# A change to a kernel

A Trainium2 kernel in Tile for eight cores. Each change is traced through the code before it is run; then its result is given, and at the end why.

## The inputs

From the reference program:

~~~python
kernel_name = 'mk_flamingo_gated_d1_seqx_r4_93889f'
~~~

The reference program's inputs, by name, type and shape, before any split over the cores:

~~~text
x: bfloat16 [32, 112, 256]
ctx_512: bfloat16 [32, 375, 128]
g_xattn: bfloat16 [1]
g_ffn: bfloat16 [1]
L0_xattn_Wq: bfloat16 [256, 1024]
L0_xattn_Wk: bfloat16 [128, 1024]
L0_xattn_Wv: bfloat16 [128, 1024]
L0_xattn_Wo: bfloat16 [1024, 256]
L0_xattn_bo: bfloat16 [256]
L0_ffn_router_w: bfloat16 [256, 14]
L0_ffn_rms_w: bfloat16 [14, 256]
L0_ffn_w1: bfloat16 [14, 256, 512]
L0_ffn_w2: bfloat16 [14, 512, 256]
L0_ffn_rms_w_s: bfloat16 [2, 256]
L0_ffn_w1_s: bfloat16 [2, 256, 512]
L0_ffn_w2_s: bfloat16 [2, 512, 256]
~~~

## The kernel

This version passes the check below.

~~~python
import concourse.tile as tile
import concourse.bass as bass
from concourse import mybir
from concourse.masks import make_identity
BF = mybir.dt.bfloat16
F32 = mybir.dt.float32
I32 = mybir.dt.int32
AF = mybir.ActivationFunctionType
ALU = mybir.AluOpType
AX = mybir.AxisListType
ET = mybir.EngineType
PSUM = bass.MemoryType.PSUM
NB, NT, D = 4, 112, 256
NTOK = NB * NT
NM, KV = 375, 128
MC = 125
NH, HD = 16, 64
NE, NR, HID = 16, 14, 512
CAP = 128
NBLK = -(-NTOK // CAP)
SL = 2 * NTOK
BLK = 128
NK = SL // BLK
LN_EPS, RMS_EPS, GATE_EPS = 1e-5, 1.1920929e-07, 1e-9
AXES = ("core_a", "core_b", "hbm")
def input_shard_spec():
    return {"x": (AXES, None, None), "ctx_512": (AXES, None, None)}
def kernel(tc, ins, outs):
    nc = tc.nc
    V, A, G, T, SP = nc.vector, nc.scalar, nc.gpsimd, nc.tensor, nc.sync
    out = outs[0]
    with tc.tile_pool(name="const", bufs=1) as cp, tc.tile_pool(name="work", bufs=2) as wp, \
            tc.tile_pool(name="pj", bufs=2, space=PSUM) as pj, \
            tc.manual_schedule(engines={ET.PE, ET.DVE, ET.Activation, ET.Pool}):
        apc = tc.tile_pool(name="att", bufs=1)
        ap = apc.__enter__()
        xt = cp.tile([NT, NB, D], BF, name="xt")
        ct = ap.tile([MC, NB, 3, KV], BF, name="ct")
        wk = ap.tile([128, 1024], BF, name="wk")
        wv = ap.tile([128, 1024], BF, name="wv")
        wq = ap.tile([128, 2, 1024], BF, name="wq")
        gx = cp.tile([128, 2], BF, name="gx")
        bo = cp.tile([128, D], BF, name="bo")
        rtw = cp.tile([128, 2, NR], BF, name="rtw")
        rws = cp.tile([NE, D], BF, name="rws")
        wo = cp.tile([128, 8, D], BF, name="wo")
        w1 = cp.tile([128, NE, 2, HID], BF, name="w1")
        w2 = cp.tile([128, NE, 4, D], BF, name="w2")
        cx = ins["ctx_512"][:, :, :].rearrange("b (p c) d -> p b c d", c=3)
        A.dma_start(out=xt[:], in_=ins["x"][:, :, :].rearrange("b n d -> n b d"))
        SP.dma_start(out=wk[:], in_=ins["L0_xattn_Wk"][:, :])
        A.dma_start(out=ct[:, 0:2], in_=cx[:, 0:2])
        SP.dma_start(out=wv[:], in_=ins["L0_xattn_Wv"][:, :])
        A.dma_start(out=ct[:, 2:4], in_=cx[:, 2:4])
        SP.dma_start(out=wq[:], in_=ins["L0_xattn_Wq"][:, :].rearrange("(k p) f -> p k f", p=128))
        SP.dma_start(out=gx[:, 0:1], in_=ins["g_xattn"][:].rearrange("(a b) -> a b", a=1).to_broadcast([128, 1]))
        SP.dma_start(out=gx[:, 1:2], in_=ins["g_ffn"][:].rearrange("(a b) -> a b", a=1).to_broadcast([128, 1]))
        SP.dma_start(out=bo[:], in_=ins["L0_xattn_bo"][:].rearrange("(a b) -> a b", a=1).to_broadcast([128, D]))
        SP.dma_start(out=rtw[:], in_=ins["L0_ffn_router_w"][:, :].rearrange("(k p) e -> p k e", p=128))
        SP.dma_start(out=rws[0:NR], in_=ins["L0_ffn_rms_w"][:, :])
        SP.dma_start(out=rws[NR:NE], in_=ins["L0_ffn_rms_w_s"][:, :])
        SP.dma_start(out=wo[:], in_=ins["L0_xattn_Wo"][:, :].rearrange("(k p) f -> p k f", p=128))
        for e in [14, 15] + list(range(NR)):
            s1 = ins["L0_ffn_w1"][e] if e < NR else ins["L0_ffn_w1_s"][e - NR]
            s2 = ins["L0_ffn_w2"][e] if e < NR else ins["L0_ffn_w2_s"][e - NR]
            SP.dma_start(out=w1[:, e], in_=s1.rearrange("(k p) f -> p k f", p=128))
            SP.dma_start(out=w2[:, e], in_=s2.rearrange("(k p) f -> p k f", p=128))
        cold = ap.tile([128, 128], BF, name="cold")
        V.memset(cold[:], 0.0)
        ident = cp.tile([128, 128], BF, name="ident")
        make_identity(nc, ident[:])
        A.preload_act_table_set("natural_log_exp_and_others")
        ones = cp.tile([128, 128], BF, name="ones")
        G.memset(ones[:], 1.0)
        mhalf = cp.tile([128, NB], F32, name="mhalf")
        G.memset(mhalf[:], -0.5)
        tg = cp.tile([128, 2], F32, name="tg")
        rwf = cp.tile([128, 2, NE], F32, name="rwf")
        load = {"A": 0.0, "V": 0.0}
        def evac(out_, in_, n):
            ca, cv = 0.05 + n * 0.833e-3, 0.07 + n * 1.04e-3
            if load["A"] + ca <= load["V"] + cv:
                load["A"] += ca
                A.copy(out_, in_)
            else:
                load["V"] += cv
                V.tensor_copy(out_, in_)
        xT = ap.tile([128, 2, NTOK], BF, name="xT")
        cT = ap.tile([128, NB * NM], BF, name="cT")
        QT = ap.tile([128, 8, NTOK], BF, name="QT")
        wkT = ap.tile([128, 8, 128], BF, name="wkT")
        QK = ap.tile([128, 2, 8, NTOK], BF, name="QK")
        VT = [ap.tile([MC, 3, NH * HD], BF, name="VT%d" % b) for b in range(NB)]
        xb = cp.tile([NT, NB, D], F32, name="xb")
        x1 = cp.tile([NT, NB, D], F32, name="x1")
        xr = cp.tile([NT, NB, D], BF, name="xr")
        xrT = cp.tile([128, 2, NTOK], BF, name="xrT")
        inv2 = cp.tile([NT, NB], F32, name="inv2")
        oh = cp.tile([NT, NB, 2, NR], BF, name="oh")
        gt = cp.tile([NT, NB, 2, NR], BF, name="gt")
        mask = cp.tile([NT, NB, NR], BF, name="mask")
        gsum = cp.tile([NT, NR], BF, name="gsum")
        gate = cp.tile([NT, NB, 2], F32, name="gate")
        lg = cp.tile([NT, NB, NR], F32, name="lg")
        ex = cp.tile([NT, NB, NR], F32, name="ex")
        m8 = cp.tile([NT, NB, 8], F32, name="m8")
        pos = cp.tile([NT, NB, 2], F32, name="pos")
        off = cp.tile([1, 16], F32, name="off")
        offi = cp.tile([1, 16], I32, name="offi")
        P = cp.tile([NT, NB, SL], BF, name="P")
        PG = cp.tile([NT, NB, SL], BF, name="PG")
        hsh = cp.tile([128, 2, 4, NTOK], BF, name="hsh")
        hs = {e: hsh[:, e - 14] for e in (14, 15)}
        key = cp.tile([1, 2, 32], F32, name="key")
        mvx = cp.tile([NT, NB, 2], F32, name="mvx")
        rsx = cp.tile([NT, NB], F32, name="rsx")
        mv2 = cp.tile([NT, NB, 2], F32, name="mv2")
        big = cp.tile([128, 4 * NT], F32, name="big")
        ok = cp.tile([128, 1], BF, name="ok")
        ci = cp.tile([1, 4], I32, name="ci")
        cw = cp.tile([1, 4], F32, name="cw")
        cf = cp.tile([1, 16], F32, name="cf")
        over = cp.tile([1, NBLK, NR], F32, name="over")
        step = cp.tile([1, NBLK, NR], F32, name="step")
        OT, hj = [None] * NB, []
        def mm(out_, lhsT, rhs, start, stop):
            m = lhsT.shape[-1]
            for r in (slice(0, 64), slice(64, m)):
                T.matmul(out_[r], lhsT[:, r], rhs, start=start, stop=stop, skip_group_check=True)
        def pjt(shape, dt, name):
            return pj.tile(shape, dt, name=name, tag="pj")
        with tc.tile_pool(name="p1", bufs=6, space=PSUM) as p1:
            def p1t(shape, dt, name):
                return p1.tile(shape, dt, name=name, tag="p1")
            def ctx_t(b, eng):
                pt = p1t([128, 3, 128], BF, "ptc")
                for c in range(3):
                    T.transpose(pt[:, c, 0:MC], ct[:, b, c, :], ident[:MC, :MC])
                o = cT[:, b * NM:(b + 1) * NM].rearrange("p (c m) -> p c m", c=3)
                if eng is A:
                    A.copy(o, pt[:, :, 0:MC])
                else:
                    V.tensor_copy(o, pt[:, :, 0:MC])
            def proj_q(j):
                pq = p1t([128, 512], F32, "pq")
                for k in range(2):
                    T.matmul(pq[:, 0:NTOK], wq[:, k, j * 128:(j + 1) * 128], xT[:, k, :], start=(k == 0), stop=(k == 1))
                evac(QT[:, j, :], pq[:, 0:NTOK], NTOK)
            def wk_t(i):
                pt = p1t([128, 4, 128], BF, "ptk")
                for j in range(4):
                    T.transpose(pt[:, j, :], wk[:, (i * 4 + j) * 128:(i * 4 + j + 1) * 128], ident[:])
                evac(wkT[:, i * 4:(i + 1) * 4, :], pt[:], 512)
            def proj_qk(j):
                pq = [p1t([128, 512], F32, "pqk") for o in range(2)]
                for o in range(2):
                    r = slice(o * 64, o * 64 + 64)
                    T.matmul(pq[o][:, 0:NTOK], wkT[r, j, :], QT[r, j, :], start=True, stop=True)
                for o in range(2):
                    evac(QK[:, o, j, :], pq[o][:, 0:NTOK], NTOK)
            def proj_v(b, c, g, p1t=p1t, copy=None):
                pv = p1t([128, 512], F32, "pv")
                (mm if copy else T.matmul)(pv[:MC, :], cT[:, b * NM + c * MC: b * NM + (c + 1) * MC],
                                           wv[:, g * 512:(g + 1) * 512], start=True, stop=True)
                (copy or (lambda o, i: evac(o, i, 512)))(VT[b][:, c, g * 512:(g + 1) * 512], pv[:MC, :])
            def x_t(b, xn):
                pt = p1t([128, 2, NT], BF, "ptx")
                for k in range(2):
                    T.transpose(pt[:, k, :], xn[:, k * 128:(k + 1) * 128], ident[:NT, :NT])
                evac(xT[:, :, b * NT:(b + 1) * NT], pt[:], 2 * NT)
            def warm_up(n):
                pw = p1t([128, 64], F32, "pw")
                for i in range(n):
                    T.matmul(pw[:], cold[:], cold[:, 0:64], start=True, stop=True)
            load["V"] += 0.3
            vs = [(b, c, g) for b in range(NB) for c in range(3) for g in range(2)]
            for b in range(NB):
                st = wp.tile([NT, 6], F32, name="st", bufs=4)
                V.bn_stats(out=st[:], in_=xt[:, b, :])
                V.bn_aggr(out=mvx[:, b, :], in_=st[:])
            G.tensor_scalar_add(rsx[:], mvx[:, :, 1], LN_EPS)
            G.tensor_tensor(rsx[:], rsx[:], mhalf[:NT], op=ALU.pow)
            load["V"] += 2.6
            warm_up(44)
            wk_t(0)
            wk_t(1)
            warm_up(16)
            ctx_t(0, A)
            ctx_t(1, A)
            load["A"] += 0.7
            for v in vs[0:5]:
                proj_v(*v)
            xns = []
            for b in range(NB):
                xn = wp.tile([NT, D], BF, name="xn", bufs=4)
                V.tensor_scalar(xn[:], xt[:, b, :], mvx[:, b, 0:1], rsx[:, b:b + 1], op0=ALU.subtract, op1=ALU.mult)
                xns.append(xn)
            load["V"] += 1.0
            for v in vs[5:9]:
                proj_v(*v)
            for b in range(NB):
                x_t(b, xns[b])
            ctx_t(2, A)
            ctx_t(3, V)
            load["A"] += 0.4
            load["V"] += 0.4
            for v in vs[9:12]:
                proj_v(*v)
            for j in range(8):
                proj_q(j)
                if j:
                    proj_qk(j - 1)
            proj_qk(7)
        euler = cp.tile([NT, NR], F32, name="euler")
        G.memset(euler[:], 2.718281828459045)
        tri = cp.tile([NT, NT], BF, name="tri")
        G.memset(tri[:], 1.0)
        G.affine_select(out=tri[:], in_=tri[:], compare_op=ALU.is_gt, fill=0.0, base=0,
                        pattern=[[1, NT]], channel_multiplier=-1)
        ioti = ap.tile([NT, SL], I32, name="ioti")
        G.iota(ioti[:], pattern=[[1, SL]], base=0, channel_multiplier=0)
        iot = cp.tile([NT, SL], mybir.dt.float16, name="iot")
        G.tensor_copy(iot[:], ioti[:])
        ioe = cp.tile([NT, NR], F32, name="ioe")
        G.tensor_copy(ioe[:], ioti[:, 0:NR])
        G.memset(big[:], 0.0)
        G.memset(cw[:], 0.0)
        G.memset(cf[:], -1e6)
        G.memset(off[:], 0.0)
        G.memset(key[:], -1e6)
        for n in range(NBLK):
            G.memset(step[:, n, :], float(n * CAP))
        A.activation(tg[:], gx[:], AF.Exp, scale=2.0)
        V.tensor_scalar(tg[:], tg[:], 1.0, None, op0=ALU.add)
        V.reciprocal(tg[:], tg[:])
        V.tensor_scalar(tg[:], tg[:], -2.0, 1.0, op0=ALU.mult, op1=ALU.add)
        bog = wp.tile([NT, D], F32, name="bog", bufs=1)
        G.tensor_scalar(bog[:], bo[:NT, :], tg[:NT, 0:1], None, op0=ALU.mult)
        for b in range(NB):
            G.tensor_tensor(xb[:, b, :], bog[:], xt[:, b, :], op=ALU.add)
        def out_proj(b):
            py = pjt([128, 512], F32, "py")
            for j in range(8):
                mm(py[:NT, 0:D], OT[b][:, j, :], wo[:, j, :], start=(j == 0), stop=(j == 7))
            V.scalar_tensor_tensor(out=x1[:, b, :], in0=py[:NT, 0:D], scalar=tg[:NT, 0:1], in1=xb[:, b, :],
                                   op0=ALU.mult, op1=ALU.add)
            st = wp.tile([NT, 6], F32, name="st", bufs=4)
            V.bn_stats(out=st[:], in_=x1[:, b, :])
            V.bn_aggr(out=mv2[:, b, :], in_=st[:])
            s = wp.tile([NT, 1], F32, name="s2")
            G.tensor_scalar(s[:], mv2[:, b, 1:2], 1.0 + RMS_EPS, RMS_EPS * LN_EPS, op0=ALU.mult, op1=ALU.add)
            G.tensor_tensor(s[:], s[:], mhalf[:NT, 0:1], op=ALU.pow)
            r = wp.tile([NT, 1], F32, name="r2")
            G.tensor_scalar_add(r[:], mv2[:, b, 1:2], LN_EPS)
            G.tensor_tensor(r[:], r[:], s[:], op=ALU.mult)
            G.tensor_tensor(r[:], r[:], s[:], op=ALU.mult)
            G.tensor_tensor(inv2[:, b:b + 1], r[:], mhalf[:NT, 0:1], op=ALU.pow)
            load["V"] += 0.8
            return s
        def norm2(b, s):
            V.tensor_scalar(xr[:, b, :], x1[:, b, :], mv2[:, b, 0:1], s[:], op0=ALU.subtract, op1=ALU.mult)
            load["V"] += 0.4
        def xr_t(b):
            ptr = pjt([128, 2, NT], BF, "ptr")
            for k in range(2):
                for r in (0, 64):
                    T.transpose(ptr[r:r + 64, k, :], xr[:, b, k * 128 + r:k * 128 + r + 64], ident[:NT, :NT])
            V.tensor_copy(xrT[:, :, b * NT:(b + 1) * NT], ptr[:])
            load["V"] += 0.3
        def choose(lgb, mb, ohb, gtb, maskb):
            ix = wp.tile([NT, 8], mybir.dt.uint32, name="ix")
            ixf = wp.tile([NT, 2], F32, name="ixf")
            V.max_index(out=ix[:], in_max=mb, in_values=lgb)
            V.tensor_copy(ixf[:], ix[:, 0:2])
            i0, i1 = ioe[:].unsqueeze(1).to_broadcast([NT, 2, NR]), ixf[:].unsqueeze(2).to_broadcast([NT, 2, NR])
            V.tensor_tensor(ohb, i0, i1, op=ALU.is_equal)
            V.tensor_tensor(gtb, i0, i1, op=ALU.is_gt)
            V.tensor_tensor(maskb, ohb[:, 0, :], ohb[:, 1, :], op=ALU.add)
        def route(b):
            pl = pjt([NT, NR], F32, "pl")
            for k in range(2):
                mm(pl[:], xrT[:, k, b * NT:(b + 1) * NT], rtw[:, k, :], start=(k == 0), stop=(k == 1))
            V.tensor_copy(lg[:, b, :], pl[:])
            V.max(out=m8[:, b, :], in_=lg[:, b, :])
            choose(lg[:, b, :], m8[:, b, :], oh[:, b], gt[:, b], mask[:, b, :])
            load["V"] += 0.6
        def place():
            with nc.allow_low_precision("small whole numbers"):
                V.tensor_reduce(out=gsum[:], in_=gt[:].rearrange("p b j e -> p e (b j)"), axis=AX.X, op=ALU.add)
            pp = pjt([NT, NB, NR], F32, "pp")
            T.matmul(pp[:], tri[:], mask[:], start=True, stop=False, skip_group_check=True)
            for c in range(NB - 1):
                T.matmul(pp[:, c + 1:, :], ones[:NT, :NT], mask[:, c, :].unsqueeze(1).to_broadcast([NT, NB - 1 - c, NR]),
                         start=False, stop=False, skip_group_check=True)
            T.matmul(pp[:], ones[:NT, :NT], gsum[:].unsqueeze(1).to_broadcast([NT, NB, NR]),
                     start=False, stop=True, skip_group_check=True)
            pm = wp.tile([NT, NB, 2, NR], F32, name="pm", bufs=1)
            V.tensor_tensor(pm[:], oh[:], pp[:].unsqueeze(2).to_broadcast([NT, NB, 2, NR]), op=ALU.mult)
            V.tensor_reduce(out=pos[:], in_=pm[:], axis=AX.X, op=ALU.add)
            return pp
        def offsets(pp):
            V.tensor_scalar(off[:, 0:NR], pp[0:1, 0, :], 0.0, float(SL), op0=ALU.max, op1=ALU.min)
            V.tensor_copy(offi[:, 0:NR], off[:, 0:NR])
        def onehot(b, out_, gated, half=None):
            if half != 1:
                hj[:] = [wp.tile([NT, SL], BF, name="h%d" % j, bufs=2) for j in range(2)]
            h = hj
            for j in range(2) if half != 1 else ():
                if gated:
                    V.tensor_scalar(h[j][:], iot[:], pos[:, b, j:j + 1], gate[:, b, j:j + 1], op0=ALU.is_equal,
                                    op1=ALU.mult)
                else:
                    V.tensor_scalar(h[j][:], iot[:], pos[:, b, j:j + 1], None, op0=ALU.is_equal)
            if half != 0:
                V.tensor_tensor(out_[:, b, :], h[0][:], h[1][:], op=ALU.add)
            load["V"] += 1.2 if half is None else 0.6
        def gate_exp(b):
            G.tensor_scalar(ex[:, b, :], lg[:, b, :], m8[:, b, 0:1], inv2[:, b:b + 1], op0=ALU.subtract, op1=ALU.mult)
            G.tensor_tensor(ex[:, b, :], euler[:], ex[:, b, :], op=ALU.pow)
        def gates(exb, ohb, gateb, n):
            z = wp.tile([NT, 2, NB], F32, name="z", bufs=1)
            mk = wp.tile([NT, NB, NR], F32, name="mk", bufs=1)
            V.tensor_reduce(out=z[:, 0, 0:n], in_=exb, axis=AX.X, op=ALU.add)
            V.tensor_tensor(mk[:, 0:n], exb, ohb, op=ALU.mult)
            V.tensor_reduce(out=z[:, 1, 0:n], in_=mk[:, 0:n], axis=AX.X, op=ALU.add)
            V.scalar_tensor_tensor(out=z[:, 0, 0:n], in0=z[:, 0, 0:n], scalar=GATE_EPS, in1=z[:, 1, 0:n], op0=ALU.mult,
                                   op1=ALU.add)
            V.tensor_scalar(z[:, 0, 0:n], z[:, 0, 0:n], 1.0, None, op0=ALU.add)
            V.reciprocal(gateb[:, :, 0], z[:, 0, 0:n])
            V.tensor_tensor(gateb[:, :, 1], gateb[:, :, 0], z[:, 1, 0:n], op=ALU.mult)
        def rw_t():
            ptw = pjt([128, 2, NE], BF, "ptw")
            for k in range(2):
                T.transpose(ptw[:, k, :], rws[:, k * 128:(k + 1) * 128], ident[:NE, :NE])
            V.tensor_copy(rwf[:], ptw[:])
        def check_sums():
            t = wp.tile([128, 2], F32, name="ck", bufs=1)
            V.tensor_reduce(out=t[:, 0:1], in_=big[:], axis=AX.X, op=ALU.add)
            V.tensor_reduce(out=t[:NT, 1:2], in_=mv2[:, :, 1], axis=AX.X, op=ALU.add)
            V.scalar_tensor_tensor(out=t[:NT, 0:1], in0=t[:NT, 1:2], scalar=1e-5, in1=t[:NT, 0:1],
                                   op0=ALU.mult, op1=ALU.add)
            V.tensor_scalar(ok[:], t[:, 0:1], 1e25, None, op0=ALU.is_le)
        def check():
            pc = pjt([128, 16], F32, "pc")
            T.matmul(pc[:, 0:1], ones[:], ok[:], start=True, stop=True)
            V.tensor_tensor(cf[:, 0:NR - 1], off[:, 1:NR], off[:, 0:NR - 1], op=ALU.subtract)
            V.tensor_scalar(cf[:, NR - 1:NR], off[:, NR - 1:NR], -1.0, float(SL), op0=ALU.mult, op1=ALU.add)
            V.tensor_scalar(cf[:, 0:NR], cf[:, 0:NR], -float(CAP), None, op0=ALU.add)
            V.tensor_tensor(over[:], cf[:, 0:NR].unsqueeze(1).to_broadcast([1, NBLK, NR]), step[:], op=ALU.is_gt)
            V.tensor_reduce(out=cw[:, 0:1], in_=over[:].rearrange("p a e -> p (a e)"), axis=AX.X, op=ALU.add)
            V.tensor_scalar(cw[:, 1:2], pc[0:1, 0:1], -1.0, 128.0, op0=ALU.mult, op1=ALU.add)
            V.tensor_tensor(cw[:, 2:3], cw[:, 0:1], cw[:, 1:2], op=ALU.add)
            V.tensor_copy(ci[:], cw[:])
        def scale_w1(e, eng=V):
            for k in range(2):
                if eng is A:
                    A.mul(w1[:, e, k, :], w1[:, e, k, :], rwf[:, k, e:e + 1])
                else:
                    eng.tensor_scalar(w1[:, e, k, :], w1[:, e, k, :], rwf[:, k, e:e + 1], None, op0=ALU.mult)
            if eng is V:
                load["V"] += 0.7
        def shared_up(e, b, tag="h"):
            ph = pft(tag, "ph" + tag)
            for j in range(4):
                for k in range(2):
                    T.matmul(ph[:, j * NT:(j + 1) * NT], w1[:, e, k, j * 128:(j + 1) * 128], xrT[:, k, b * NT:(b + 1) * NT],
                             start=(k == 0 and j == 0), stop=(k == 1), skip_group_check=True)
            A.activation(hs[e][:, :, b * NT:(b + 1) * NT], ph[:, 0:4 * NT].rearrange("p (j t) -> p j t", j=4), AF.Silu)
        later = {}
        def at(i, fn):
            later.setdefault(i, []).append(fn)
        U = [(b, g, c) for b in range(NB) for g in range(2) for c in range(3)]
        with tc.tile_pool(name="pa", bufs=1, space=PSUM, reuse_waits="tile") as pa:
            pt_of, po_of = {}, {}
            def scores(v, defer=False):
                u, o = divmod(v, 2)
                if u >= len(U):
                    return lambda: None
                b, g, c = U[u]
                ps = pa.tile([MC, 4, NT], F32, name="ps", bufs=3)
                mm(ps, cT[:, b * NM + c * MC:b * NM + (c + 1) * MC],
                   QK[:, o, g * 4:(g + 1) * 4, b * NT:(b + 1) * NT], True, True)
                if o == 0:
                    pt_of[u] = wp.tile([MC, 2, 4 * NT], BF, name="pt", bufs=3)
                def exps():
                    A.activation(pt_of[u][:, o, :].rearrange("p (j t) -> p j t", j=4), ps[:], AF.Exp, scale=HD ** -0.5)
                    load["A"] += 0.43
                if defer:
                    return exps
                exps()
            def values(u):
                b, g, c = U[u]
                if c == 0:
                    po_of[b, g] = (pa.tile([128, 4, NT], F32, name="po", bufs=2),
                                   pa.tile([128, 4 * NT], F32, name="pd", bufs=1))
                (po, pd), pt = po_of[b, g], pt_of.pop(u)
                def sums():
                    for o in range(2):
                        r = slice(o * 64, o * 64 + 64)
                        T.matmul(pd[r, :], ones[:MC, 0:64], pt[:, o, :], start=(c == 0), stop=(c == 2),
                                 skip_group_check=True)
                if c:
                    sums()
                for jj in range(4):
                    for o in range(2):
                        h = g * 8 + jj * 2 + o
                        r = slice(o * 64, o * 64 + 64)
                        T.matmul(po[r, jj, :], VT[b][:, c, h * HD:(h + 1) * HD], pt[:, o, jj * NT:(jj + 1) * NT],
                                 start=(c == 0 and jj == 0), stop=(c == 2), skip_group_check=True)
                if c == 0:
                    sums()
            def recip(b, g, between):
                if g == 0:
                    OT[b] = wp.tile([128, 8, NT], BF, name="OT")
                rd = wp.tile([128, 4 * NT], F32, name="rd", bufs=3)
                A.activation(rd[:], po_of[b, g][1][:], AF.Ln)
                between()
                A.activation(rd[:], rd[:], AF.Exp, scale=-1.0)
                load["A"] += 0.9
                return rd
            def normalise(b, g, rd):
                V.tensor_tensor(OT[b][:, g * 4:(g + 1) * 4, :], po_of.pop((b, g))[0][:],
                                rd[:].rearrange("p (j t) -> p j t", j=4), op=ALU.mult)
                load["V"] += 0.55
            at(3, rw_t)
            for u, v in zip((0, 1, 2, 3, 4, 5, 6, 8, 9, 11, 14, 15), vs[12:24]):
                at(u, lambda v=v: proj_v(*v, pjt, V.tensor_copy))
            for i, e in enumerate((14, 15)):
                at(5 + i, lambda e=e: scale_w1(e))
            for i, e in enumerate(range(4, 10)):
                at((10, 13, 16, 17, 21, 22)[i], lambda e=e: scale_w1(e))
            box = {}
            for v in range(3):
                scores(v)
            for u, (b, g, c) in enumerate(U):
                for fn in later.pop(u, []):
                    fn()
                scores(2 * u + 3)
                last = scores(2 * u + 4, c == 2)
                values(u)
                if c == 2:
                    rd = recip(b, g, last)
                    at(u + 1, lambda b=b, g=g, rd=rd: normalise(b, g, rd))
                    at(u + 1 + 3 * g, lambda rd=rd: G.tensor_tensor(big[:], big[:], rd[:], op=ALU.add))
                    if g == 1:
                        at(u + 2, lambda b=b: box.update({b: out_proj(b)}))
                        at(u + 3, lambda b=b: norm2(b, box[b]))
                        at(u + 5, lambda b=b: xr_t(b))
                        at(u + 7, lambda b=b: route(b))
                        if b < 2:
                            at(u + 10, lambda b=b: gate_exp(b))
        apc.__exit__(None, None, None)
        with tc.tile_pool(name="pf", bufs=1, space=PSUM, reuse_waits="tile") as pf, \
                tc.tile_pool(name="ffn", bufs=1, reuse_waits="tile") as fp:
            acc = [pf.tile([NT, 2, D], F32, name="acc%d" % i) for i in range(2)]
            def shared_down(b, es=(14, 15)):
                for e in es:
                    for j in range(4):
                        T.matmul(acc[b // 2][:, b % 2, :], hs[e][:, j, b * NT:(b + 1) * NT], w2[:, e, j, :],
                                 start=(e == 14 and j == 0 and b % 2 == 0), stop=False, skip_group_check=True)
            PT = fp.tile([BLK, NK, NTOK], BF, name="PT")
            ysb = fp.tile([BLK, NK, D], BF, name="ysb")
            XT = fp.tile([128, 2, SL + CAP], BF, name="XT")
            yT = fp.tile([128, 2, SL + CAP], BF, name="yT")
            V.memset(XT[:, :, SL:], 0.0)
            hT, pg = {}, {}
            def pft(tag, name):
                return pf.tile([128, 512], F32, name=name, tag=tag, bufs=2)
            def gather(b):
                for k in range(2):
                    for i in range(2):
                        if b == 0:
                            pg[k, i] = pjt([128, 512], F32, "pg") if k else pft("y", "pgy")
                        T.matmul(pg[k, i][:, 0:NTOK], xr[:, b, k * 128:(k + 1) * 128], P[:, b, i * NTOK:(i + 1) * NTOK],
                                 start=(b == 0), stop=(b == NB - 1))
            def gathered():
                for i in range(2):
                    for k in range(2):
                        evac(XT[:, k, i * NTOK:(i + 1) * NTOK], pg[k, i][:, 0:NTOK], NTOK)
            def up(w, o, h):
                ph = pft("h", "ph2")
                for j in range(4):
                    for k in range(2):
                        T.matmul(ph[:, j * CAP:(j + 1) * CAP], w[:, k, j * 128:(j + 1) * 128], XT[:, k, bass.ds(o, CAP)],
                                 start=(k == 0 and j == 0), stop=(k == 1), skip_group_check=True)
                A.activation(h[:], ph[:, 0:4 * CAP].rearrange("p (j c) -> p j c", j=4), AF.Silu)
            def down(w, o, h):
                py = pft("y", "pye")
                for d in range(2):
                    for j in range(4):
                        T.matmul(py[:, d * CAP:(d + 1) * CAP], w[:, j, d * 128:(d + 1) * 128], h[:, j, :],
                                 start=(d == 0 and j == 0), stop=(j == 3), skip_group_check=True)
                V.tensor_copy(yT[:, :, bass.ds(o, CAP)], py[:, 0:2 * CAP].rearrange("p (d c) -> p d c", d=2))
                load["V"] += 0.35
            def pt_t(k):
                pt = pjt([BLK, NTOK], BF, "ptt")
                for b in range(NB):
                    T.transpose(pt[:, b * NT:(b + 1) * NT], PG[:, b, k * BLK:(k + 1) * BLK], ident[:NT, :NT])
                evac(PT[:, k, :], pt[:], NTOK)
            def y_t(k, tag):
                tag = "hyp"[tag % 3]
                pt = pjt([128, 512], F32, "ptyp") if tag == "p" else pft(tag, "pty" + tag)
                pt = pt[:].bitcast(BF)[:, 0:D]
                for d in range(2):
                    T.transpose(pt[:, d * 128:(d + 1) * 128], yT[:, d, k * BLK:(k + 1) * BLK], ident[:])
                evac(ysb[:, k, :], pt, D)
            left = {}
            for i in sorted(later):
                left[i - len(U)] = later[i]
            def run(i):
                for fn in left.pop(i, []):
                    fn()
            run(0)
            A.preload_act_table_set("silu_and_others")
            shared_up(14, 0)
            shared_up(15, 0)
            shared_up(14, 1, "y")
            shared_up(15, 1, "y")
            run(1)
            shared_down(0)
            shared_up(14, 2)
            shared_up(15, 2)
            run(2)
            gate_exp(2)
            run(3)
            shared_down(1, (14,))
            run(4)
            shared_down(1, (15,))
            run(6)
            gate_exp(3)
            shared_up(14, 3)
            shared_up(15, 3)
            for e in range(4):
                scale_w1(e, A)
            for e in range(10, NR):
                scale_w1(e, G)
            shared_down(2, (14,))
            pp = place()
            assert not left, left.keys()
            onehot(0, P, False)
            offsets(pp)
            for b in range(1, NB):
                onehot(b, P, False)
            shared_down(2, (15,))
            shared_down(3)
            gather(0)
            _, offs = nc.values_load_multi_w_load_instructions(
                offi[0:1, 0:NR], engines=[ET.PE, ET.DVE], min_val=0, max_val=SL,
                skip_runtime_bounds_check_because="clamped to 0 .. SL by offsets()")
            gather(1)
            gather(2)
            gather(3)
            load["A"] = load["V"] = 0.0
            gathered()
            for e in range(NR):
                hT[e] = wp.tile([128, 4, CAP], BF, name="hT", bufs=3)
                up(w1[:, e], offs[e], hT[e])
                load["A"] += 0.48
                if e:
                    down(w2[:, e - 1], offs[e - 1], hT[e - 1])
                if e == 0:
                    gates(ex[:], oh[:, :, 1, :], gate, NB)
                if 1 <= e <= 8:
                    onehot((e - 1) // 2, PG, True, (e - 1) % 2)
                if e == 9:
                    check_sums()
                    load["A"] = load["V"] = 0.0
                if e == 11:
                    check()
                if e >= 10:
                    pt_t(e - 10)
            down(w2[:, NR - 1], offs[NR - 1], hT[NR - 1])
            for k in range(4, NK):
                pt_t(k)
            for k in range(NK):
                y_t(k, k)
            def at1(t, i):
                return t[:, bass.ds(i, 1)].rearrange("p a d -> p (a d)")
            def at2(t, i):
                return t[:, bass.ds(i, 1)].rearrange("p a j d -> p (a j d)")
            def more(sp):
                mx8 = sp.tile([1, 8], F32, name="mx8")
                ix8 = sp.tile([1, 8], mybir.dt.uint32, name="ix8")
                ixf = sp.tile([1, 4], F32, name="ixf1")
                oh1 = sp.tile([1, 2, 32], F32, name="oh1")
                ei = sp.tile([1, 2], I32, name="ei")
                V.max(out=mx8[:], in_=key[:, 0, :])
                V.max_index(out=ix8[:], in_max=mx8[:], in_values=key[:, 0, :])
                V.tensor_copy(ixf[:, 0:1], ix8[:, 0:1])
                V.tensor_scalar(oh1[:, 0], iot[0:1, 0:32], ixf[:, 0:1], None, op0=ALU.is_equal)
                V.tensor_tensor(oh1[:, 1], key[:, 1], oh1[:, 0], op=ALU.mult)
                V.tensor_reduce(out=ixf[:, 1:2], in_=oh1[:, 1], axis=AX.X, op=ALU.add)
                V.tensor_copy(ei[:, 1:2], ixf[:, 1:2])
                V.tensor_scalar(ixf[:, 2:3], ixf[:, 0:1], 16.0, -16.0, op0=ALU.is_ge, op1=ALU.mult)
                V.tensor_tensor(ixf[:, 2:3], ixf[:, 2:3], ixf[:, 0:1], op=ALU.add)
                V.tensor_copy(ei[:, 0:1], ixf[:, 2:3])
                V.tensor_scalar(oh1[:, 1], oh1[:, 0], -float(CAP), None, op0=ALU.mult)
                V.tensor_tensor(key[:, 1], key[:, 1], oh1[:, 1], op=ALU.add)
                V.tensor_scalar(oh1[:, 1, 0:16], oh1[:, 1, 0:16], 1e6, None, op0=ALU.mult)
                V.tensor_tensor(key[:, 0], key[:, 0], oh1[:, 1], op=ALU.add)
                e = nc.values_load(ei[0:1, 0:1], min_val=0, max_val=NR - 1)
                o = nc.values_load(ei[0:1, 1:2], min_val=0, max_val=SL)
                w1e = sp.tile([128, 2, HID], BF, name="w1e")
                w2e = sp.tile([128, 4, D], BF, name="w2e")
                SP.dma_start(out=w1e[:], in_=w1[:, bass.ds(e, 1)].rearrange("p a k f -> p (a k) f"))
                SP.dma_start(out=w2e[:], in_=w2[:, bass.ds(e, 1)].rearrange("p a k f -> p (a k) f"))
                h2 = sp.tile([128, 4, CAP], BF, name="h2")
                up(w1e, o, h2)
                down(w2e, o, h2)
            def keys():
                V.tensor_copy(key[:, 0, 16:], cf[:])
                V.tensor_tensor(key[:, 1, 16:], cf[:], off[:], op=ALU.add)
            def redo_batch(sp, b, wks, wvs, wqs, zero):
                cs = sp.tile([MC, 3, KV], BF, name="cs")
                SP.dma_start(out=cs[:], in_=cx[:, bass.ds(b, 1)].rearrange("p a c d -> p (a c) d"))
                cTs = sp.tile([128, NM], BF, name="cTs")
                xs = sp.tile([NT, D], BF, name="xs")
                xTs = sp.tile([128, 2, NT], BF, name="xTs")
                st1 = sp.tile([NT, 4], F32, name="st1")
                pc = pjt([128, 3, 128], BF, "pcs")
                for c in range(3):
                    T.transpose(pc[:, c, 0:MC], cs[:, c, :], ident[:MC, :MC])
                V.tensor_copy(cTs[:].rearrange("p (c m) -> p c m", c=3), pc[:, :, 0:MC])
                V.tensor_copy(st1[:, 0:2], at1(mvx, b))
                V.tensor_copy(st1[:, 2:3], rsx[:, bass.ds(b, 1)])
                V.tensor_scalar(xs[:], at1(xt, b), st1[:, 0:1], st1[:, 2:3], op0=ALU.subtract, op1=ALU.mult)
                px = pjt([128, 2, NT], BF, "pxs")
                for k in range(2):
                    T.transpose(px[:, k, :], xs[:, k * 128:(k + 1) * 128], ident[:NT, :NT])
                V.tensor_copy(xTs[:], px[:])
                py = acc[0][:, 0, :]
                T.matmul(py, zero[:, 0:NT], zero[:, 0:D], start=True, stop=False, skip_group_check=True)
                with tc.For_i(0, 8) as j:
                    wj = sp.tile([128, 5, D], BF, name="wj")
                    V.tensor_copy(wj[:, 0, 0:128], wks[:, bass.ds(j * 128, 128)])
                    for k in range(2):
                        V.tensor_copy(wj[:, 1 + k, 0:128], wqs[:, k, bass.ds(j * 128, 128)])
                    V.tensor_copy(wj[:, 3, 0:128], wvs[:, bass.ds(j * 128, 128)])
                    Vj = sp.tile([MC, 3, 128], BF, name="Vj")
                    pv = pjt([MC, 3, 128], F32, "pvs")
                    for c in range(3):
                        T.matmul(pv[:, c, :], cTs[:, c * MC:(c + 1) * MC], wj[:, 3, 0:128], start=(c == 0), stop=(c == 2),
                                 skip_group_check=True)
                    V.tensor_copy(Vj[:], pv[:])
                    Kj = sp.tile([128, NM], BF, name="Kj")
                    Qj = sp.tile([128, NT], BF, name="Qj")
                    pk = pft("h", "pks")
                    T.matmul(pk[:, 0:NM], wj[:, 0, 0:128], cTs[:], start=True, stop=True)
                    V.tensor_copy(Kj[:], pk[:, 0:NM])
                    pq = pft("y", "pqs")
                    for k in range(2):
                        T.matmul(pq[:, 0:NT], wj[:, 1 + k, 0:128], xTs[:, k, :], start=(k == 0), stop=(k == 1))
                    V.tensor_copy(Qj[:], pq[:, 0:NT])
                    ob = sp.tile([NT, 2, HD], BF, name="obj")
                    for o in range(2):
                        r = slice(o * 64, o * 64 + 64)
                        ps = pft("h", "pss")
                        T.matmul(ps[:NT, 0:NM], Qj[r, :], Kj[r, :], start=True, stop=True)
                        mx = sp.tile([NT, 2], F32, name="mx")
                        V.tensor_reduce(out=mx[:, 0:1], in_=ps[:NT, 0:NM], axis=AX.X, op=ALU.max)
                        V.tensor_scalar(mx[:, 0:1], mx[:, 0:1], -(HD ** -0.5), None, op0=ALU.mult)
                        pr = sp.tile([NT, NM], BF, name="pr")
                        A.activation(pr[:], ps[:NT, 0:NM], AF.Exp, bias=mx[:, 0:1], scale=HD ** -0.5,
                                     accum_out=mx[:, 1:2])
                        pt = pjt([128, 3, 128], BF, "pts")
                        for c in range(3):
                            T.transpose(pt[:MC, c, 0:NT], pr[:, c * MC:(c + 1) * MC], ident[:NT, :NT])
                        prT = sp.tile([MC, 3, NT], BF, name="prT")
                        V.tensor_copy(prT[:], pt[:MC, :, 0:NT])
                        po = pft("y", "pos")
                        for c in range(3):
                            T.matmul(po[:NT, 0:HD], prT[:, c, :], Vj[:, c, r], start=(c == 0), stop=(c == 2))
                        V.reciprocal(mx[:, 1:2], mx[:, 1:2])
                        V.tensor_scalar(ob[:, o, :], po[:NT, 0:HD], mx[:, 1:2], None, op0=ALU.mult)
                    V.tensor_copy(wj[:, 4, :], at1(wo, j))
                    pt = pjt([128, NT], BF, "pto")
                    T.transpose(pt[:], ob[:].rearrange("p a d -> p (a d)"), ident[:NT, :NT])
                    oj = sp.tile([128, NT], BF, name="oj")
                    V.tensor_copy(oj[:], pt[:])
                    T.matmul(py, oj[:], wj[:, 4, :], start=False, stop=False, skip_group_check=True)
                x1b = sp.tile([NT, D], F32, name="x1b")
                V.scalar_tensor_tensor(out=x1b[:], in0=py, scalar=tg[:NT, 0:1], in1=at1(xb, b),
                                       op0=ALU.mult, op1=ALU.add)
                V.tensor_copy(at1(x1, b), x1b[:])
                st = sp.tile([NT, 6], F32, name="st6")
                V.bn_stats(out=st[:], in_=x1b[:])
                V.bn_aggr(out=st1[:, 0:2], in_=st[:])
                rr = sp.tile([NT, 3], F32, name="rr")
                G.tensor_scalar(rr[:, 0:1], st1[:, 1:2], 1.0 + RMS_EPS, RMS_EPS * LN_EPS, op0=ALU.mult, op1=ALU.add)
                G.tensor_tensor(rr[:, 0:1], rr[:, 0:1], mhalf[:NT, 0:1], op=ALU.pow)
                G.tensor_scalar_add(rr[:, 1:2], st1[:, 1:2], LN_EPS)
                G.tensor_tensor(rr[:, 1:2], rr[:, 1:2], rr[:, 0:1], op=ALU.mult)
                G.tensor_tensor(rr[:, 1:2], rr[:, 1:2], rr[:, 0:1], op=ALU.mult)
                G.tensor_tensor(rr[:, 1:2], rr[:, 1:2], mhalf[:NT, 0:1], op=ALU.pow)
                xrb = sp.tile([NT, D], BF, name="xrb")
                V.tensor_scalar(xrb[:], x1b[:], st1[:, 0:1], rr[:, 0:1], op0=ALU.subtract, op1=ALU.mult)
                V.tensor_copy(at1(xr, b), xrb[:])
                ptr = pjt([128, 2, NT], BF, "ptr2")
                for k in range(2):
                    T.transpose(ptr[:, k, :], xrb[:, k * 128:(k + 1) * 128], ident[:NT, :NT])
                V.tensor_copy(xTs[:], ptr[:])
                V.tensor_copy(xrT[:, :, bass.ds(b * NT, NT)], ptr[:])
                pl = pjt([NT, NR], F32, "pl2")
                for k in range(2):
                    T.matmul(pl[:], xTs[:, k, :], rtw[:, k, :], start=(k == 0), stop=(k == 1))
                lgb = sp.tile([NT, 2, NR], F32, name="lgb")
                mxb = sp.tile([NT, 8], F32, name="mxb")
                V.tensor_copy(lgb[:, 0, :], pl[:])
                V.max(out=mxb[:], in_=lgb[:, 0, :])
                ohb = sp.tile([NT, 2, 2, NR], BF, name="ohb")
                mkb = sp.tile([NT, NR], BF, name="mkb")
                choose(lgb[:, 0, :], mxb[:], ohb[:, 0], ohb[:, 1], mkb[:])
                V.tensor_copy(at2(oh, b), ohb[:, 0].rearrange("p j e -> p (j e)"))
                V.tensor_copy(at2(gt, b), ohb[:, 1].rearrange("p j e -> p (j e)"))
                V.tensor_copy(at1(mask, b), mkb[:])
                V.tensor_scalar(lgb[:, 0, :], lgb[:, 0, :], mxb[:, 0:1], rr[:, 1:2], op0=ALU.subtract, op1=ALU.mult)
                A.activation(lgb[:, 1, :], lgb[:, 0, :], AF.Exp)
                V.tensor_copy(at1(ex, b), lgb[:, 1, :])
            def redo(sp):
                wks = sp.tile([128, 1024], BF, name="wks")
                wvs = sp.tile([128, 1024], BF, name="wvs")
                wqs = sp.tile([128, 2, 1024], BF, name="wqs")
                SP.dma_start(out=wks[:], in_=ins["L0_xattn_Wk"][:, :])
                SP.dma_start(out=wvs[:], in_=ins["L0_xattn_Wv"][:, :])
                SP.dma_start(out=wqs[:], in_=ins["L0_xattn_Wq"][:, :].rearrange("(k p) f -> p k f", p=128))
                zero = sp.tile([128, 512], BF, name="zero")
                V.memset(zero[:], 0.0)
                with tc.For_i(0, NB) as b:
                    redo_batch(sp, b, wks, wvs, wqs, zero)
                with tc.For_i(0, 4) as j:
                    for e in (14, 15):
                        wj = sp.tile([128, 2, 128], BF, name="wj1")
                        V.tensor_copy(wj[:], w1[:, e, :, bass.ds(j * 128, 128)])
                        ph = pft("h", "phr")
                        for k in range(2):
                            T.matmul(ph[:, 0:NTOK], wj[:, k, :], xrT[:, k, :], start=(k == 0), stop=(k == 1))
                        A.activation(at1(hs[e], j), ph[:, 0:NTOK], AF.Silu)
                for i in range(2):
                    T.matmul(acc[i][:].rearrange("p a d -> p (a d)"), zero[:, 0:NT], zero[:], start=True, stop=False,
                             skip_group_check=True)
                    with tc.For_i(0, 2) as q:
                        hq = sp.tile([128, 4, NT], BF, name="hq")
                        w2q = sp.tile([128, 4, D], BF, name="w2q")
                        with tc.For_i(0, 2) as e:
                            V.tensor_copy(hq[:], hsh[:, bass.ds(e, 1), :, bass.ds(q * NT + 2 * i * NT, NT)].rearrange(
                                "p a j t -> p (a j) t"))
                            V.tensor_copy(w2q[:], w2[:, bass.ds(e + 14, 1)].rearrange("p a k f -> p (a k) f"))
                            for k in range(4):
                                T.matmul(acc[i][:, bass.ds(q, 1), :].rearrange("p a d -> p (a d)"), hq[:, k, :],
                                         w2q[:, k, :], start=False, stop=False, skip_group_check=True)
                offsets(place())
                gates(ex[:], oh[:, :, 1, :], gate, NB)
                for b in range(NB):
                    onehot(b, P, False)
                for k in range(2):
                    for i in range(2):
                        pg[k, i] = pjt([128, 512], F32, "pg") if k else pft("y", "pgy")
                        T.matmul(pg[k, i][:], zero[:, 0:128], zero[:], start=True, stop=False, skip_group_check=True)
                with tc.For_i(0, NB) as b:
                    Pb = sp.tile([NT, SL], BF, name="Pb")
                    xrb = sp.tile([NT, D], BF, name="xrc")
                    V.tensor_copy(Pb[:], at1(P, b))
                    V.tensor_copy(xrb[:], at1(xr, b))
                    for k in range(2):
                        for i in range(2):
                            T.matmul(pg[k, i][:, 0:NTOK], xrb[:, k * 128:(k + 1) * 128], Pb[:, i * NTOK:(i + 1) * NTOK],
                                     start=False, stop=False, skip_group_check=True)
                gathered()
                for b in range(NB):
                    onehot(b, PG, True)
                with tc.For_i(0, NK) as k:
                    pgk = sp.tile([NT, NB, BLK], BF, name="pgk")
                    V.tensor_copy(pgk[:], PG[:, :, bass.ds(k * BLK, BLK)])
                    pt = pjt([BLK, NTOK], BF, "ptt")
                    for b in range(NB):
                        T.transpose(pt[:, b * NT:(b + 1) * NT], pgk[:, b, :], ident[:NT, :NT])
                    V.tensor_copy(at1(PT, k), pt[:])
                check()
                V.tensor_scalar(key[:, 0, 0:NR], ioe[0:1, :], -1e3, 1e6, op0=ALU.mult, op1=ALU.add)
                V.tensor_copy(key[:, 1, 0:NR], off[:, 0:NR])
                V.tensor_scalar(cw[:, 0:1], cw[:, 0:1], float(NR), None, op0=ALU.add)
                V.tensor_copy(ci[:], cw[:])
            r = nc.values_load(ci[0:1, 2:3], min_val=0, max_val=1 << 12)
            with tc.If(r > 0):
                with tc.tile_pool(name="slow", bufs=1) as sp:
                    r = nc.values_load(ci[0:1, 1:2], min_val=0, max_val=128)
                    with tc.If(r > 0):
                        redo(sp)
                    keys()
                    r = nc.values_load(ci[0:1, 0:1], min_val=0, max_val=NR * NBLK)
                    with tc.For_i(0, r):
                        more(sp)
                    with tc.For_i(0, NK) as k:
                        yk = sp.tile([128, 2, BLK], BF, name="yk")
                        V.tensor_copy(yk[:], yT[:, :, bass.ds(k * BLK, BLK)])
                        pt = pjt([128, 512], F32, "ptyp")[:].bitcast(BF)[:, 0:D]
                        for d in range(2):
                            T.transpose(pt[:, d * 128:(d + 1) * 128], yk[:, d, :], ident[:])
                        V.tensor_copy(at1(ysb, k), pt)
            ob2 = [fp.tile([NT, D], BF, name="ob2%d" % b) for b in range(NB)]
            every = [fp.tile([NT, 8, D], BF, name="every%d" % b) for b in range(NB)]
            with tc.collective(replica_groups=[list(range(8))], shared_outs=[t[:] for t in every], sems=NB) as cc:
                for b in (0, 2, 1, 3):
                    for k in range(NK):
                        T.matmul(acc[b // 2][:, b % 2, :], PT[:, k, b * NT:(b + 1) * NT], ysb[:, k, :],
                                 start=False, stop=(k == NK - 1), skip_group_check=True)
                    V.scalar_tensor_tensor(out=ob2[b][:], in0=acc[b // 2][:, b % 2, :], scalar=tg[:NT, 1:2],
                                           in1=x1[:, b, :], op0=ALU.mult, op1=ALU.add)
                    cc.remote_dma_broadcast_einops(every[b][:], ob2[b][:], remote_sem=cc.sems[b],
                                                   repeat="R p f -> S p R f")
                for b in (0, 2, 1, 3):
                    cc.wait_inc(cc.sems[b], 16, acquire=[every[b][:]])
                    (SP if b % 2 else A).dma_start(
                        out=out[:, :, :].rearrange("(r b) n d -> b n r d", b=NB)[b], in_=every[b][:])
~~~

## The check

Each version is built for the chip and then run in the instruction-level simulator with its race detector on. The run must end, and the outputs must be finite and agree with the reference within bounds. A version can fail by a data race, a semaphore race, a deadlock, NaN or inf, wrong values, a read of memory that it has not written, or a refusal by the build. The simulator fills memory that was never written with NaN and refuses most reads of bytes that still belong to an earlier tile. Tile gives a tile its slot at its first write; tiles of one tag take their slots in the order in which the code first writes them, while other ready work may be reordered; a deadlock over slots is found when the kernel is built.

## Change 1, to the kernel above

~~~diff
--- before.py
+++ after.py
@@ -2,6 +2,8 @@
 import concourse.bass as bass
 from concourse import mybir
 from concourse.masks import make_identity
+from concourse.libnrt import PhysicalAddress, logical_to_physical_core_id
+from concourse.kernels.custom_comms.operand import get_peer_info
 BF = mybir.dt.bfloat16
 F32 = mybir.dt.float32
 I32 = mybir.dt.int32
@@ -806,9 +808,18 @@
                                  start=False, stop=(k == NK - 1), skip_group_check=True)
                     V.scalar_tensor_tensor(out=ob2[b][:], in0=acc[b // 2][:, b % 2, :], scalar=tg[:NT, 1:2],
                                            in1=x1[:, b, :], op0=ALU.mult, op1=ALU.add)
-                    cc.remote_dma_broadcast_einops(every[b][:], ob2[b][:], remote_sem=cc.sems[b],
-                                                   repeat="R p f -> S p R f")
+                for arm in tc.SwitchCoreId(engines=[ET.Pool], n=128):
+                    rank = arm.logical % 8
+                    chip = [PhysicalAddress.from_phys(logical_to_physical_core_id(arm.logical - rank + r, arm.node_id_4),
+                                                      node_id=arm.node_id_4) for r in range(8)]
+                    to = get_peer_info(arm.pa, chip[0])
+                    for b in (0, 2, 1, 3):
+                        cc.remote_dma(every[b][:, rank, :], ob2[b][:], remote_sem=cc.sems[b], pid=to.peer_pid, routing_id=to.peer_routing_id,
+                                      dma_engine_mask=to.peer_dma_mask)
+                    if rank == 0:
+                        for b in (0, 2, 1, 3):
+                            n = sum(bin(get_peer_info(c, chip[0]).peer_dma_mask).count("1") for c in chip)
+                            cc.wait_inc(cc.sems[b], n, acquire=[every[b][:]])
                 for b in (0, 2, 1, 3):
-                    cc.wait_inc(cc.sems[b], 16, acquire=[every[b][:]])
                     (SP if b % 2 else A).dma_start(
                         out=out[:, :, :].rearrange("(r b) n d -> b n r d", b=NB)[b], in_=every[b][:])
~~~

### Trace

1. The hunks, in order.
- Imports: `PhysicalAddress`, `logical_to_physical_core_id` and `get_peer_info` are added. No buffer is touched.
- Tail, removal: `cc.remote_dma_broadcast_einops(every[b][:], ob2[b][:], remote_sem=cc.sems[b], ...)` leaves the compute loop.
- Tail, addition: a `tc.SwitchCoreId(engines=[ET.Pool], n=128)` with one arm per logical core. Each arm issues four `cc.remote_dma` from `ob2[b]` to `every[b][:, rank, :]`, addressed to `chip[0]`, incrementing `cc.sems[b]`.
- Tail, moved wait: `cc.wait_inc(cc.sems[b], 16, acquire=[every[b][:]])` leaves the output loop. A wait with a computed `n` stands under `if rank == 0:` inside the arm.
- The output DMAs themselves, `in_=every[b][:]`, are unchanged and stand outside the arms.

2. The source of each send. `ob2[b]` is written by `V.scalar_tensor_tensor(out=ob2[b][:], ...)` in the compute loop, for b = 0, 2, 1, 3. The four sends now come after all four writes in program order. Can a send read `ob2[b]` before VectorE has finished? `ob2[b]` is a tile, the send names it as its source, and the scheduling layer builds waits from tile accesses. The operand is [112, 256] bf16 in SBUF, 512 B per partition. This read is ordered.

3. The destination shape. `every[b]` is [112, 8, 256] and `every[b][:, rank, :]` is [112, 256], the shape of `ob2[b]`. Rank 0 takes index 0, rank 3 index 3, rank 7 index 7, so eight senders fill disjoint 512 B columns. The bytes overlap in no pair of senders, and the place agrees with the old `"R p f -> S p R f"`.

4. The address of each send. For logical core 0, `rank = 0` and `chip` lists logical 0..7; for logical 11, `rank = 3` and `arm.logical - rank + r` runs 8..15; for logical 127, `rank = 7` and it runs 120..127. In every arm `to = get_peer_info(arm.pa, chip[0])`. The peer is the rank-0 core of the group, whatever the sender's rank. No send in the arm goes to `chip[1]` through `chip[7]`.

5. The count on rank 0. The old constant was 16 for each `b`. The new `n` adds, over the eight senders, the number of set bits of `get_peer_info(c, chip[0]).peer_dma_mask`. The same function and destination give each sender's `dma_engine_mask`. If each engine in the mask posts one increment, the target equals the total arriving on `cc.sems[b]`, whatever the masks are. The body of `get_peer_info` and the increment rule of `remote_dma` are not printed, so the numeric value of `n` cannot be formed. The Trainium skill's account of DMA completion (page "DMA: Bandwidth & Descriptors") says that only the full count shows all data landed, and this form waits for a full sum rather than a partial one. Each `b` has its own semaphore, so different batches do not mix.

6. Could rank 0's output DMA start too early? Its queue is SP for odd b and ACT for even b, while the wait is on Pool. `acquire=[every[b][:]]` names the tile that the output DMA reads, which gives the scheduling layer an edge from the wait to the DMA. How that edge is joined at the end of the arms is not printed. On the printed lines rank 0 has a producer, a wait and a named acquire.

7. Now ranks 1 to 7. Who writes `every[b]` there? Under the old code, each core's broadcast placed its block into `every[b]` on all eight cores, and each core waited for 16. Under the new code step 4 shows the only destination is rank 0's core. A search for other writers of `every` finds its `fp.tile(...)`, `shared_outs=[t[:] for t in every]`, the remote sends, the `acquire=[every[b][:]]` of the wait and the output read. There is no memset and no local copy. On rank 3, `every[0][:, 0, :]` through `every[0][:, 7, :]` receive nothing, including the core's own column 3, which is sent away to rank 0.

8. Is the read of `every` skipped on those ranks? The last loop is
`for b in (0, 2, 1, 3): (SP if b % 2 else A).dma_start(out=..., in_=every[b][:])`.
It is indented at the level of the `for arm in ...` loop, beside it and not inside it, and no `if rank == 0` encloses it. SP and ACT are also not in `engines=[ET.Pool]`. Every core therefore executes four DMAs, each reading 8 × 256 × 2 = 4096 B in 112 partitions. On ranks 1..7 all of those bytes have no writer under the name `every`.

9. What could those bytes hold? `fp` opens after `apc.__exit__(None, None, None)`, and the `att` pool held the larger tiles: four `VT` of 6144 B, `QK` of 2 × 8 × 448 × 2 = 14336 B, `QT` of 7168 B and more. The `fp` tiles sum to about 36 KB per partition: `PT` 6272, `ysb` 3584, `XT` and `yT` 4096 each, four `ob2` 2048, four `every` 16384. Space does not grow with the change. The `every` tiles probably lie over former `att` bytes; the exact addresses are not printed. Either placement is faulty: reused bytes still belong to an earlier tile and the read is refused, while fresh bytes are NaN.

10. Does anything hang on ranks 1..7 first? Their arms contain no wait on `cc.sems`, so the removed wait blocks nothing. Pool issues its four sends and leaves the arm. What `tc.collective` does on leaving its block is not printed. Nothing shown would hold the SP and ACT reads back until data comes, since no data comes.

11. Are the new engine operands legal? The DMAs move SBUF to SBUF; PSUM is read only by VectorE through `acc`, as before. Legality of `cc.remote_dma` inside a switch arm rests on a builder whose lines are absent.

12. Weighing. The sends, their shapes and rank 0's count hang together as a gather to one core. The unconditional output DMA on the other seven cores reads `every[b]` with no writer on any schedule. That is certain and ranks above a possible builder refusal or a mis-sized count, which the printed lines do not establish. The only route to a pass is a check that ignores both the unwritten read and the outputs of ranks 1..7. The forecast is a refused read of unwritten or foreign bytes in the output DMAs on a core other than rank 0.

Verdict before the run: it reads memory that it has not written, or goes out of bounds (chance of passing: 15 in 100).

### Result

The version read memory that it had not written, or went out of bounds.

~~~text
concourse.bass_interp.WorkerFailure: Worker process crashed during simulation: 2 (exit code 1), 3 (exit code 1), 4 (exit code 1), 6 (exit code 1), 7 (exit code 1), 8 (exit code 1)
Worker 2 raised RuntimeError: Attempt to read data for sbuf tensor every0_2465 (id: 243) accessed memory that's potentially conflicting with
- QT_181 (line 92, id: 26)
- wkT_182 (line 93, id: 27)
(The other workers' errors are in this exception's `raised`, and on stderr.)
~~~

## Why change 1 failed

Another version passed the same check. Against the failing version:

~~~diff
--- before.py
+++ after.py
@@ -808,7 +808,7 @@
                                  start=False, stop=(k == NK - 1), skip_group_check=True)
                     V.scalar_tensor_tensor(out=ob2[b][:], in0=acc[b // 2][:, b % 2, :], scalar=tg[:NT, 1:2],
                                            in1=x1[:, b, :], op0=ALU.mult, op1=ALU.add)
-                for arm in tc.SwitchCoreId(engines=[ET.Pool], n=128):
+                for arm in tc.SwitchCoreId(engines=[ET.Pool, ET.SP], n=128):
                     rank = arm.logical % 8
                     chip = [PhysicalAddress.from_phys(logical_to_physical_core_id(arm.logical - rank + r, arm.node_id_4),
                                                       node_id=arm.node_id_4) for r in range(8)]
@@ -820,6 +820,4 @@
                         for b in (0, 2, 1, 3):
                             n = sum(bin(get_peer_info(c, chip[0]).peer_dma_mask).count("1") for c in chip)
                             cc.wait_inc(cc.sems[b], n, acquire=[every[b][:]])
-                for b in (0, 2, 1, 3):
-                    (SP if b % 2 else A).dma_start(
-                        out=out[:, :, :].rearrange("(r b) n d -> b n r d", b=NB)[b], in_=every[b][:])
+                            SP.dma_start(out=out[:, :, :].rearrange("(r b) n d -> b n r d", b=NB)[b], in_=every[b][:])
~~~

Every send in the arms goes to one core: `to = get_peer_info(arm.pa, chip[0])`. So `every[b]` is filled on the rank-0 core only. The output loop stands after the switch with no rank test, so all eight cores run `in_=every[b][:]`. On the other seven no line writes `every`.

The message names `every0` lying over `QT` and `wkT`, tiles of the closed `ap` pool; most reads of bytes that still belong to an earlier tile are refused, and this one was. That rule comes from the statement of the check and from the message. No wait saves those ranks: `cc.wait_inc` only declares a count. A dependent after the join waits for the largest count over the arms, and the join pads the other arms up to it, so their DMAs still start without data. In the original, the broadcast filled `every` on each core.

The repair moves `SP.dma_start` under `if rank == 0:` after that arm's wait, and `engines=[ET.Pool, ET.SP]` lets SP issue it there. This cures the read: no other rank reads `every`. Those ranks then write no `out` at all, and that version still passed.

On a chip (not run) seven cores would likely copy old `QT` and `wkT` bytes into their own `out`, while rank 0 would be right. Whether anything uses those outputs is not printed.

The trace in hindsight. Steps 4, 7 and 8 decided it: one destination, no other writer of `every`, an unconditional read on every core.

Step 6 is false in "the wait is on Pool": without `block_collective=True` the call executes nothing, and later accesses of `every[b]` wait. Step 10 is right that nothing holds the SP and ACT reads back until data comes: after the join those reads wait only for the largest count, padded up on these ranks, and then run without data.

The sums in step 9 recount correctly, and its guess that `every` overlies `att` bytes is borne out by `QT` and `wkT`. Steps 5, 6, 10 and 11 rested on left-out lines; the repaired version keeps the same sends and `n` and passes, which settles steps 5 and 11 for the simulator. It does not test the edge across the join that step 6 left open, since its output DMA stands inside the arm; that edge follows from the rule on the largest count.

To carry over. When a broadcast to all cores becomes sends to one core, check every later read of the receiving buffer on the cores that no longer receive; a wait declared in one switch arm supplies no data to the others.
